# Norm denominators moved from ScalarE square root to a GpSimd power, and a deeper software pipeline across blocks in the FP4 feed-forward stage

A Trainium2 kernel in Tile, reviewed for correctness before it was run.

## The reference

~~~python
import numpy as np
import jax
import jax.numpy as jnp
def _softmax(x, axis=-1):
    return jax.nn.softmax(x, axis=axis)
def _gelu(x):
    return jax.nn.gelu(x, approximate=True)
def _silu(x):
    return jax.nn.silu(x)
def _sigmoid(x):
    return jax.nn.sigmoid(x)
def _layernorm(x, axis=-1, eps=1e-05):
    m = jnp.mean(x, axis=axis, keepdims=True)
    v = jnp.var(x, axis=axis, keepdims=True)
    return (x - m) / jnp.sqrt(v + eps)
def _scatter_add(tgt, idx, src, axis=0):
    return tgt.at[idx].add(src)
def _segment_sum(src, seg, n):
    return jax.ops.segment_sum(src, seg, n)
kernel_name = 'mk_seq_postln_d2_jaxref_r4_7ae0bc'
def setup_inputs(seed: int=0):
    np.random.seed(seed)
    _w = jnp.asarray
    def _L0_attn_setup():
        import jax, jax.numpy as jnp
        import numpy as np
        B, T, C, H = (4, 1024, 512, 16)
        Dh = C // H
        def _feature_map(x):
            return jax.nn.elu(x) + 1.0
        key = jax.random.key(seed)
        ks = jax.random.split(key, 7)
        s = 0.02
        return {'x': jax.random.normal(ks[0], (B, T, C), dtype=jnp.float32), 'cos': jax.random.uniform(ks[1], (T, Dh), dtype=jnp.float32), 'sin': jax.random.uniform(ks[2], (T, Dh), dtype=jnp.float32), 'Wq': jax.random.normal(ks[3], (C, C), dtype=jnp.float32) * s, 'Wk': jax.random.normal(ks[4], (C, C), dtype=jnp.float32) * s, 'Wv': jax.random.normal(ks[5], (C, C), dtype=jnp.float32) * s, 'Wo': jax.random.normal(ks[6], (C, C), dtype=jnp.float32) * s}
    _L0_attn_in = _L0_attn_setup()
    def _L0_ffn_setup():
        import jax, jax.numpy as jnp
        import numpy as np
        _FP4_LUT = jnp.array([0.0, 0.5, 1.0, 1.5, 2.0, 3.0, 4.0, 6.0, -0.0, -0.5, -1.0, -1.5, -2.0, -3.0, -4.0, -6.0], dtype=jnp.float32)
        GROUP_SIZE = 128
        EPS = 1e-06
        def _dequant_fp4(packed_i32, scales_f16, group_size):
            out_f, in_p = packed_i32.shape
            w = packed_i32.astype(jnp.uint32)
            shifts = jnp.arange(8, dtype=jnp.uint32) * 4
            nib = w[:, :, None] >> shifts & jnp.uint32(15)
            vals = _FP4_LUT[nib.astype(jnp.int32)].reshape(out_f, in_p * 8)
            s = scales_f16.astype(jnp.float32).T
            s_full = jnp.repeat(s, group_size, axis=1)
            return vals * s_full
        key = jax.random.key(seed)
        k1, k2, k3, k4, k5 = jax.random.split(key, 5)
        B, S, H, I = (4, 512, 512, 1408)
        x = jax.random.normal(k1, (B, S, H), dtype=jnp.float32)
        gate_up_packed = jax.random.randint(k2, (2 * I, H // 8), 0, 2147483647, dtype=jnp.int32)
        gate_up_scales = jax.random.uniform(k3, (H // GROUP_SIZE, 2 * I), dtype=jnp.float32).astype(jnp.float16)
        down_packed = jax.random.randint(k4, (H, I // 8), 0, 2147483647, dtype=jnp.int32)
        down_scales = jax.random.uniform(k5, (I // GROUP_SIZE, H), dtype=jnp.float32).astype(jnp.float16)
        return {'x': x, 'gate_up_packed': gate_up_packed, 'gate_up_scales': gate_up_scales, 'down_packed': down_packed, 'down_scales': down_scales}
    _L0_ffn_in = _L0_ffn_setup()
    def _L1_attn_setup():
        import jax, jax.numpy as jnp
        import numpy as np
        from jax import lax
        B, L, H = (2, 1024, 512)
        NH = 16
        DK = H // NH
        C = 64
        EPS = 1e-05
        N_LAYER = 24
        def _gla_chunk(q, k, v, gf):
            b, Ls, dk = q.shape
            dv = v.shape[-1]
            n = Ls // C
            qc = q.reshape(b, n, C, dk).transpose(1, 0, 2, 3)
            kc = k.reshape(b, n, C, dk).transpose(1, 0, 2, 3)
            vc = v.reshape(b, n, C, dv).transpose(1, 0, 2, 3)
            gc = gf.reshape(b, n, C, dk).transpose(1, 0, 2, 3)
            Bc = jnp.cumsum(gc, axis=2)
            tril = jnp.tril(jnp.ones((C, C), bool))
            def step(S, inp):
                qh, kh, vh, Bh = inp
                Blast = Bh[:, -1, :]
                D = Bh[:, :, None, :] - Bh[:, None, :, :]
                A = jnp.einsum('bid,bjd,bijd->bij', qh, kh, jnp.exp(D))
                A = jnp.where(tril, A, 0.0)
                o_intra = jnp.einsum('bij,bjv->biv', A, vh)
                o_inter = jnp.einsum('bid,bdv->biv', qh * jnp.exp(Bh), S)
                kd = kh * jnp.exp(Blast[:, None, :] - Bh)
                S_new = S * jnp.exp(Blast)[..., None] + jnp.einsum('bjd,bjv->bdv', kd, vh)
                return (S_new, o_intra + o_inter)
            S0 = jnp.zeros((b, dk, dv), q.dtype)
            _, o = lax.scan(step, S0, (qc, kc, vc, Bc))
            return o.transpose(1, 0, 2, 3).reshape(b, Ls, dv)
        key = jax.random.key(seed)
        ks = jax.random.split(key, 7)
        std = 0.02
        return {'hidden_states': jax.random.normal(ks[0], (B, L, H), jnp.float32), 'Wq': jax.random.normal(ks[1], (DK, H), jnp.float32) * std, 'Wk': jax.random.normal(ks[2], (DK, H), jnp.float32) * std, 'Wog': jax.random.normal(ks[3], (H, H), jnp.float32) * std, 'Wig': jax.random.normal(ks[4], (H, H), jnp.float32) * std, 'Wo': jax.random.normal(ks[5], (H, H), jnp.float32) * (std / np.sqrt(2 * N_LAYER)), 'g_norm_w': jnp.ones((H,), jnp.float32)}
    _L1_attn_in = _L1_attn_setup()
    def _L1_ffn_setup():
        import jax, jax.numpy as jnp
        import numpy as np
        B, S, D, DFF = (4, 1024, 512, 2048)
        CAPACITY_FACTOR = 0.5
        K = int(CAPACITY_FACTOR * S)
        key = jax.random.key(seed)
        ks = jax.random.split(key, 5)
        hidden_states = jax.random.normal(ks[0], (B, S, D), dtype=jnp.float32)
        router_weight = jax.random.normal(ks[1], (D,), dtype=jnp.float32) * 0.02
        router_bias = jnp.zeros((1,), dtype=jnp.float32)
        w1 = jax.random.normal(ks[2], (D, DFF), dtype=jnp.float32) * (1.0 / np.sqrt(D))
        b1 = jnp.zeros((DFF,), dtype=jnp.float32)
        w2 = jax.random.normal(ks[3], (DFF, D), dtype=jnp.float32) * (1.0 / np.sqrt(DFF))
        b2 = jnp.zeros((D,), dtype=jnp.float32)
        return {'hidden_states': hidden_states, 'router_weight': router_weight, 'router_bias': router_bias, 'w1': w1, 'b1': b1, 'w2': w2, 'b2': b2}
    _L1_ffn_in = _L1_ffn_setup()
    _d = {'L0_attn_x': _L0_attn_in['x'], 'L0_attn_cos': _L0_attn_in['cos'], 'L0_attn_sin': _L0_attn_in['sin'], 'L0_attn_Wq': _L0_attn_in['Wq'], 'L0_attn_Wk': _L0_attn_in['Wk'], 'L0_attn_Wv': _L0_attn_in['Wv'], 'L0_attn_Wo': _L0_attn_in['Wo'], 'L0_ffn_gate_up_packed': _L0_ffn_in['gate_up_packed'], 'L0_ffn_gate_up_scales': _L0_ffn_in['gate_up_scales'], 'L0_ffn_down_packed': _L0_ffn_in['down_packed'], 'L0_ffn_down_scales': _L0_ffn_in['down_scales'], 'L1_attn_Wq': _L1_attn_in['Wq'], 'L1_attn_Wk': _L1_attn_in['Wk'], 'L1_attn_Wog': _L1_attn_in['Wog'], 'L1_attn_Wig': _L1_attn_in['Wig'], 'L1_attn_Wo': _L1_attn_in['Wo'], 'L1_attn_g_norm_w': _L1_attn_in['g_norm_w'], 'L1_ffn_router_weight': _L1_ffn_in['router_weight'], 'L1_ffn_router_bias': _L1_ffn_in['router_bias'], 'L1_ffn_w1': _L1_ffn_in['w1'], 'L1_ffn_b1': _L1_ffn_in['b1'], 'L1_ffn_w2': _L1_ffn_in['w2'], 'L1_ffn_b2': _L1_ffn_in['b2']}
    _x0 = _d['L0_attn_x']
    _d['L0_attn_x'] = jax.random.normal(jax.random.fold_in(jax.random.key(seed), 1), (2, 1024, 512), dtype=_x0.dtype)
    del _x0
    return _d
def reference(L0_attn_x, L0_attn_cos, L0_attn_sin, L0_attn_Wq, L0_attn_Wk, L0_attn_Wv, L0_attn_Wo, L0_ffn_gate_up_packed, L0_ffn_gate_up_scales, L0_ffn_down_packed, L0_ffn_down_scales, L1_attn_Wq, L1_attn_Wk, L1_attn_Wog, L1_attn_Wig, L1_attn_Wo, L1_attn_g_norm_w, L1_ffn_router_weight, L1_ffn_router_bias, L1_ffn_w1, L1_ffn_b1, L1_ffn_w2, L1_ffn_b2):
    def _L0_attn_ref(x, cos, sin, Wq, Wk, Wv, Wo):
        import jax, jax.numpy as jnp
        import numpy as np
        B, T, C, H = (4, 1024, 512, 16)
        Dh = C // H
        def _feature_map(x):
            return jax.nn.elu(x) + 1.0
        b, t, c = x.shape
        h, dh = (H, c // H)
        def proj(W):
            y = jnp.einsum('btc,oc->bto', x, W)
            return y.reshape(b, t, h, dh).transpose(0, 2, 1, 3)
        q = _feature_map(proj(Wq))
        k = _feature_map(proj(Wk))
        v = proj(Wv)
        kv = jnp.einsum('bhtd,bhte->bhde', k, v)
        z = 1.0 / (jnp.einsum('bhtd,bhd->bht', q, k.sum(axis=2)) + 1e-06)
        out = jnp.einsum('bhtd,bhde,bht->bhte', q, kv, z)
        out = out.transpose(0, 2, 1, 3).reshape(b, t, c)
        return jnp.einsum('btc,oc->bto', out, Wo)
    def _L0_ffn_ref(x, gate_up_packed, gate_up_scales, down_packed, down_scales):
        import jax, jax.numpy as jnp
        import numpy as np
        _FP4_LUT = jnp.array([0.0, 0.5, 1.0, 1.5, 2.0, 3.0, 4.0, 6.0, -0.0, -0.5, -1.0, -1.5, -2.0, -3.0, -4.0, -6.0], dtype=jnp.float32)
        GROUP_SIZE = 128
        EPS = 1e-06
        def _dequant_fp4(packed_i32, scales_f16, group_size):
            out_f, in_p = packed_i32.shape
            w = packed_i32.astype(jnp.uint32)
            shifts = jnp.arange(8, dtype=jnp.uint32) * 4
            nib = w[:, :, None] >> shifts & jnp.uint32(15)
            vals = _FP4_LUT[nib.astype(jnp.int32)].reshape(out_f, in_p * 8)
            s = scales_f16.astype(jnp.float32).T
            s_full = jnp.repeat(s, group_size, axis=1)
            return vals * s_full
        I = gate_up_packed.shape[0] // 2
        w_gu = _dequant_fp4(gate_up_packed, gate_up_scales, GROUP_SIZE)
        w_down = _dequant_fp4(down_packed, down_scales, GROUP_SIZE)
        gate_up = jnp.einsum('bsh,oh->bso', x, w_gu)
        gate, up = (gate_up[..., :I], gate_up[..., I:])
        h = jax.nn.silu(gate) * up
        y = jnp.einsum('bsi,hi->bsh', h, w_down)
        rms = jnp.sqrt(jnp.mean(y * y, axis=-1, keepdims=True) + EPS)
        return y / rms
    def _L1_attn_ref(hidden_states, Wq, Wk, Wog, Wig, Wo, g_norm_w):
        import jax, jax.numpy as jnp
        import numpy as np
        from jax import lax
        B, L, H = (2, 1024, 512)
        NH = 16
        DK = H // NH
        C = 64
        EPS = 1e-05
        N_LAYER = 24
        def _gla_chunk(q, k, v, gf):
            b, Ls, dk = q.shape
            dv = v.shape[-1]
            n = Ls // C
            qc = q.reshape(b, n, C, dk).transpose(1, 0, 2, 3)
            kc = k.reshape(b, n, C, dk).transpose(1, 0, 2, 3)
            vc = v.reshape(b, n, C, dv).transpose(1, 0, 2, 3)
            gc = gf.reshape(b, n, C, dk).transpose(1, 0, 2, 3)
            Bc = jnp.cumsum(gc, axis=2)
            tril = jnp.tril(jnp.ones((C, C), bool))
            def step(S, inp):
                qh, kh, vh, Bh = inp
                Blast = Bh[:, -1, :]
                D = Bh[:, :, None, :] - Bh[:, None, :, :]
                A = jnp.einsum('bid,bjd,bijd->bij', qh, kh, jnp.exp(D))
                A = jnp.where(tril, A, 0.0)
                o_intra = jnp.einsum('bij,bjv->biv', A, vh)
                o_inter = jnp.einsum('bid,bdv->biv', qh * jnp.exp(Bh), S)
                kd = kh * jnp.exp(Blast[:, None, :] - Bh)
                S_new = S * jnp.exp(Blast)[..., None] + jnp.einsum('bjd,bjv->bdv', kd, vh)
                return (S_new, o_intra + o_inter)
            S0 = jnp.zeros((b, dk, dv), q.dtype)
            _, o = lax.scan(step, S0, (qc, kc, vc, Bc))
            return o.transpose(1, 0, 2, 3).reshape(b, Ls, dv)
        x = hidden_states
        q = jax.nn.softmax(x @ Wq.T, axis=-1)
        k = jax.nn.sigmoid(x @ Wk.T)
        v = x
        gf = jax.nn.log_sigmoid(-k)
        o = _gla_chunk(q, k, v, gf)
        go = o @ Wog.T + x @ Wig.T
        on = o * lax.rsqrt(jnp.mean(o * o, axis=-1, keepdims=True) + EPS) * g_norm_w
        o = on * (go * jax.nn.sigmoid(go))
        return o @ Wo.T
    def _L1_ffn_ref(hidden_states, router_weight, router_bias, w1, b1, w2, b2):
        import jax, jax.numpy as jnp
        import numpy as np
        B, S, D, DFF = (4, 1024, 512, 2048)
        CAPACITY_FACTOR = 0.5
        K = int(CAPACITY_FACTOR * S)
        b, s, d = hidden_states.shape
        scores = jnp.einsum('bsd,d->bs', hidden_states, router_weight) + router_bias[0]
        top_scores, indices = jax.lax.top_k(scores, K)
        weights = jax.nn.sigmoid(top_scores)
        selected = jnp.take_along_axis(hidden_states, indices[:, :, None], axis=1)
        h = jax.nn.gelu(jnp.einsum('bkd,df->bkf', selected, w1) + b1)
        processed = jnp.einsum('bkf,fd->bkd', h, w2) + b2
        weighted = processed * weights[:, :, None]
        flat = hidden_states.reshape(b * s, d)
        flat_idx = (indices + jnp.arange(b)[:, None] * s).reshape(-1)
        out = flat.at[flat_idx].add(weighted.reshape(b * K, d))
        return out.reshape(b, s, d)
    x = L0_attn_x
    x = _layernorm(x + _L0_attn_ref(x, L0_attn_cos, L0_attn_sin, L0_attn_Wq, L0_attn_Wk, L0_attn_Wv, L0_attn_Wo), axis=-1)
    x = _layernorm(x + _L0_ffn_ref(x, L0_ffn_gate_up_packed, L0_ffn_gate_up_scales, L0_ffn_down_packed, L0_ffn_down_scales), axis=-1)
    x = _layernorm(x + _L1_attn_ref(x, L1_attn_Wq, L1_attn_Wk, L1_attn_Wog, L1_attn_Wig, L1_attn_Wo, L1_attn_g_norm_w), axis=-1)
    x = _layernorm(x + _L1_ffn_ref(x, L1_ffn_router_weight, L1_ffn_router_bias, L1_ffn_w1, L1_ffn_b1, L1_ffn_w2, L1_ffn_b2), axis=-1)
    return x
_drawn_inputs = setup_inputs
def setup_inputs(seed=0):
    import zlib
    import numpy as np
    out = dict(_drawn_inputs(seed))
    spreads = {'L1_attn_g_norm_w': (1.0, 0.6), 'L1_ffn_b1': (0.0, 0.542), 'L1_ffn_b2': (0.0, 0.365)}
    factors = {'L0_attn_Wq': 8.0,
     'L0_attn_Wk': 8.0,
     'L0_attn_Wv': 6.115,
     'L0_attn_Wo': 6.081,
     'L1_attn_Wq': 8.0,
     'L1_attn_Wk': 8.0,
     'L1_attn_Wog': 4.808,
     'L1_attn_Wig': 2.831}
    for name, (base, spread) in spreads.items():
        noise = np.random.default_rng([zlib.crc32(name.encode()), seed]).standard_normal(out[name].shape)
        drawn = base * np.exp(spread * noise) if base else spread * noise
        out[name] = jnp.asarray(drawn.astype(out[name].dtype))
    for name, factor in factors.items():
        out[name] = (out[name] * factor).astype(out[name].dtype)
    return out
~~~

## The kernel before

This version passed the check below.

~~~python
from contextlib import ExitStack
import numpy as np
import concourse.bass as bass
import concourse.tile as tile
from concourse import mybir
from concourse._compat import with_exitstack
F32 = mybir.dt.float32
F32R = mybir.dt.float32r
F16 = mybir.dt.float16
BF16 = mybir.dt.bfloat16
I32 = mybir.dt.int32
AF = mybir.ActivationFunctionType
ALU = mybir.AluOpType
AX = mybir.AxisListType
PSUM = bass.MemoryType.PSUM
DRAM = bass.MemoryType.DRAM
P = 128
B, T, C = 2, 1024, 512
NB = 4
KC = C // P
I_FF = 1408
NI = I_FF // P
DFF = 2048
NF = DFF // P
TOPK = 512
CH = 64
FG = 2 * NI
CODE = -(1 << 31) + 0x0E000000
UNIT = 2.0**14
def _constants():
    t = np.arange(P)
    tt, ii = t[:, None], t[None, :]
    same = (tt // CH) == (ii // CH)
    mid = (ii // CH) * CH + CH // 2 - 1
    e1 = np.where(same & (tt > mid) & (tt <= ii), 1.0, 0.0)
    e1 -= np.where(same & (tt > ii) & (tt <= mid), 1.0, 0.0)
    e2 = np.where(ii < CH, (tt > ii) & (tt < CH), (tt >= CH) & (tt <= ii)) * 1.0
    e3 = (tt <= ii) * 1.0
    parts = {
        "ident": np.eye(P),
        "cm": -np.concatenate([e1, -e1, e2, e3], axis=1),
        "suf": -1.0 * (tt > ii),
        "caus": same & (tt <= ii),
        "tril": ii < tt,
        "heads": np.concatenate([(tt // 32) == (ii // 32), (tt // 32) == np.arange(4)[None, :]], axis=1),
        "one": np.ones((P, 1)),
        "eps5": np.full((P, 1), 1e-5),
        "eps6": np.full((P, 1), 1e-6),
        "eps5q": np.full((P, 1), 1e-5 / 4),
    }
    at, n = {}, 0
    for name, a in parts.items():
        at[name] = (n, a.shape[1])
        n += a.shape[1]
    table = np.concatenate([np.asarray(a, np.float32) for a in parts.values()], axis=1)
    shift = (28 - 4 * (t % 8)).astype(np.int32)[:, None]
    return table, at, shift
_TABLE, _AT, _SHIFT = _constants()
@with_exitstack
def body(ctx: ExitStack, tc: tile.TileContext, a: dict, out: bass.AP):
    nc = tc.nc
    cpool = ctx.enter_context(tc.tile_pool(name="const", bufs=1))
    xpool = ctx.enter_context(tc.tile_pool(name="x", bufs=1))
    xtp = ctx.enter_context(tc.tile_pool(name="xT", bufs=3))
    wpool = ctx.enter_context(tc.tile_pool(name="w", bufs=1))
    sp = ctx.enter_context(tc.tile_pool(name="small", bufs=3))
    pmm = ctx.enter_context(tc.tile_pool(name="pmm", bufs=4, space=PSUM))
    pacc = ctx.enter_context(tc.tile_pool(name="pacc", bufs=4, space=PSUM))
    dram = ctx.enter_context(tc.tile_pool(name="dram", bufs=1, space=DRAM))
    def mm_bank(name):
        return pmm.tile([P, 512], F32, tag="mm", name=name)
    def acc_bank(name):
        return pacc.tile([P, 512], F32, tag="acc", name=name)
    table = cpool.tile([P, _TABLE.shape[1]], F32, name="table")
    nc.scalar.dma_start(out=table, in_=a["table"])
    def const(name):
        at, n = _AT[name]
        return table[:, at : at + n]
    ident = const("ident")
    wa0 = wpool.tile([P, 4, KC, C], F32, tag="A", name="wa0")
    Wq, Wk, Wv, Wo = (wa0[:, i] for i in range(4))
    x_t = [xpool.tile([P, 4, C], F32, tag=f"x{i}", name=f"x{i}") for i in range(NB)]
    def load_w(dst, name):
        nc.sync.dma_start(out=dst, in_=a[name].rearrange("(k p) o -> p k o", p=P))
    def load_xT(blk):
        t = xtp.tile([P, KC, 512], F32, tag="xT", name=f"x0T{blk}")
        nc.sync.dma_start(
            out=t, in_=a["xT"][:, blk * 512 : (blk + 1) * 512].rearrange("(k p) t -> p k t", p=P)
        )
        return t
    load_w(Wk, "WkT")
    xT = {0: load_xT(0)}
    load_w(Wv, "WvT")
    xT[1] = load_xT(1)
    load_w(Wq, "WqT")
    load_w(Wo, "WoT")
    for blk in range(NB):
        nc.scalar.dma_start(
            out=x_t[blk], in_=a["x"][blk * 512 : (blk + 1) * 512, :].rearrange("(c p) d -> p c d", p=P)
        )
    shift = cpool.tile([P, 1], I32, name="shift")
    nc.scalar.dma_start(out=shift, in_=a["shift"])
    gw = cpool.tile([P, KC], F32, name="gw")
    nc.scalar.dma_start(out=gw, in_=a["gw"])
    b1 = cpool.tile([P, NF], F32, name="b1")
    nc.scalar.dma_start(out=b1, in_=a["b1"])
    rw = cpool.tile([P, C], F32, name="rw")
    nc.scalar.dma_start(out=rw, in_=a["rw"].to_broadcast([P, C]))
    b2 = cpool.tile([P, C], F32, name="b2")
    nc.scalar.dma_start(out=b2, in_=a["b2"].to_broadcast([P, C]))
    rb = cpool.tile([P, 1], F32, name="rb")
    nc.scalar.dma_start(out=rb, in_=a["rb"].to_broadcast([P, 1]))
    wqk = cpool.tile([P, KC, 64], F32, name="wqk")
    nc.scalar.dma_start(out=wqk[:, :, 0:32], in_=a["W1qT"].rearrange("(k p) o -> p k o", p=P))
    nc.scalar.dma_start(out=wqk[:, :, 32:64], in_=a["W1kT"].rearrange("(k p) o -> p k o", p=P))
    def layernorm(x, mv, eps="eps5"):
        n = x.shape[1]
        rs = sp.tile([P, 4], F32, tag="rs", name="rs")
        nc.scalar.activation(rs[:, :n], mv[:, :, 1], AF.Sqrt, bias=const(eps))
        nc.vector.reciprocal(rs[:, :n], rs[:, :n])
        for i in range(n):
            nc.vector.tensor_scalar(x[:, i], x[:, i], mv[:, i, 0:1], rs[:, i : i + 1], ALU.subtract, ALU.mult)
    def row_stats(mv, x):
        st = sp.tile([P, 6], F32, tag="st", name="st")
        nc.vector.bn_stats(st, x)
        nc.vector.bn_aggr(mv, st)
    def transposed(x, name):
        pt = mm_bank(name)
        for k in range(KC):
            nc.tensor.transpose(pt[:, k * P : (k + 1) * P], x[:, k * P : (k + 1) * P], ident)
        return pt
    def transpose_block(blk, name):
        t = xtp.tile([P, KC, 512], F32, tag="xT", name=name)
        for i in range(4):
            pt = transposed(x_t[blk][:, i], f"{name}p")
            nc.scalar.copy(t[:, :, i * P : (i + 1) * P], pt.rearrange("p (k t) -> p k t", k=KC))
        return t
    def split_block(blk, name, pool):
        hi = xtp.tile([P, KC, 512], F32R, tag="xT", name=f"{name}h")
        lo = pool.tile([P, KC, 512], F32R, tag="lo", name=f"{name}l")
        for i in range(4):
            pt = transposed(x_t[blk][:, i], f"{name}p").rearrange("p (k t) -> p k t", k=KC)
            cut = slice(i * P, (i + 1) * P)
            nc.scalar.copy(hi[:, :, cut], pt)
            nc.vector.tensor_sub(lo[:, :, cut], pt, hi[:, :, cut].bitcast(F32))
        return hi, lo
    def project(ps, lhs, w, start=True, stop=True):
        for k in range(KC):
            nc.tensor.matmul(ps, lhs[:, k], w[:, k], start=start and k == 0, stop=stop and k == KC - 1)
    fp4 = ctx.enter_context(ExitStack())
    wfp4 = fp4.enter_context(tc.tile_pool(name="wfp4", bufs=1))
    wgu = wfp4.tile([P, KC, 2 * I_FF], F32R, name="wgu")
    wdn = wfp4.tile([P, NI, C], F32, name="wdn")
    gus = wfp4.tile([KC * FG, P], F16, name="gus")
    nc.scalar.dma_start(out=gus, in_=a["gus"].rearrange("k (f p) -> (k f) p", p=P))
    s1 = ctx.enter_context(ExitStack())
    wk = s1.enter_context(tc.tile_pool(name="s1", bufs=2))
    dq = s1.enter_context(tc.tile_pool(name="dq", bufs=2))
    def unpack(dst, packed, scales, n):
        pk = dq.tile([P, 704], I32, tag="pk", name="pk")[:, :n]
        src = bass.AP(packed.tensor, packed.offset, [packed.ap[0], (0, 8), packed.ap[1]])
        nc.sync.dma_start(out=pk, in_=src)
        nc.vector.tensor_scalar(pk, pk, shift, 3, ALU.logical_shift_left, ALU.arith_shift_right)
        nc.vector.tensor_scalar(pk, pk, CODE, None, ALU.bitwise_and)
        half = pk.bitcast(F16).rearrange("p (n two) -> p n two", two=2)[:, :, 1]
        if scales is None:
            nc.gpsimd.tensor_scalar(dst, half, UNIT, None, ALU.mult)
        else:
            sc = dq.tile([P, C], F16, tag="sc", name="sc")[:, :n]
            nc.sync.dma_start(out=sc, in_=scales.to_broadcast([P, n]))
            nc.vector.scalar_tensor_tensor(dst, half, UNIT, sc, ALU.mult, ALU.mult)
    def unpacking():
        n = 704
        for j in range(2 * I_FF // n):
            cut = slice(j * n, (j + 1) * n)
            for g in range(KC):
                yield wgu[:, g, cut], a["gu"][16 * g : 16 * (g + 1), cut], None, n
        for g in range(NI):
            yield wdn[:, g], a["dn"][16 * g : 16 * (g + 1), :], a["dns"][g : g + 1, :], C
    to_unpack = unpacking()
    def unpack_some(n):
        for _ in range(n):
            job = next(to_unpack, None)
            if job is not None:
                unpack(*job)
    def elu1(dst, ps):
        e = wk.tile([P, C], F32, tag="e", name="e")
        nc.vector.tensor_scalar_min(e, ps, 0.0)
        nc.scalar.activation(e, e, AF.Exp)
        nc.vector.scalar_tensor_tensor(dst, ps, 0.0, e, ALU.max, ALU.add)
    for b in range(B):
        kv = [acc_bank(f"kv{b}_{c}") for c in range(KC)]
        pending = None
        def add_kv(i, k, v):
            for c in range(KC):
                nc.tensor.matmul(
                    kv[c][:, : P + 1], k[:, c * P : (c + 1) * P], v[:, c], start=i == 0, stop=i == 7
                )
        for i in range(8):
            lhs = xT[2 * b + i // 4][:, :, (i % 4) * P : (i % 4 + 1) * P]
            kp, vp = mm_bank("kp"), mm_bank("vp")
            project(kp, lhs, Wk)
            project(vp, lhs, Wv)
            if pending is not None:
                add_kv(*pending)
            k = wk.tile([P, C], F32, tag="k", name="k")
            elu1(k, kp)
            v = wk.tile([P, KC, P + 1], F32, tag="v", name="v")
            nc.gpsimd.memset(v[:, :, P : P + 1], 1.0)
            nc.scalar.copy(v[:, :, :P], vp.rearrange("p (c e) -> p c e", c=KC))
            pending = (i, k, v)
            unpack_some(1)
        add_kv(*pending)
        kvm = wk.tile([P, KC, P + 4], F32, tag="kvm", name="kvm", bufs=1)
        heads = const("heads")
        for c in range(KC):
            nc.vector.tensor_mul(kvm[:, c, :P], kv[c][:, :P], heads[:, :P])
            nc.vector.tensor_scalar_mul(kvm[:, c, P:], heads[:, P:], kv[c][:, P : P + 1])
        for j in range(2):
            blk = 2 * b + j
            qT = []
            for c in range(KC):
                qp = mm_bank("qp")
                for k in range(KC):
                    nc.tensor.matmul(
                        qp, Wq[:, k, c * P : (c + 1) * P], xT[blk][:, k], start=k == 0, stop=k == KC - 1
                    )
                q = wk.tile([P, 512], F32, tag="q", name="q", bufs=4)
                elu1(q, qp)
                qT.append(q)
            if blk < 2:
                xT[blk + 2] = load_xT(blk + 2)
            mv = sp.tile([P, 4, 2], F32, tag="mv", name="mv")
            for i in range(4):
                oz = wk.tile([P, KC, 4, 32], F32, tag="oz", name="oz")
                for h in range(2):
                    num = mm_bank("num")[:, : 2 * (P + 4)].rearrange("p (c e) -> p c e", c=2)
                    for c in range(2):
                        nc.tensor.matmul(
                            num[:, c], qT[2 * h + c][:, i * P : (i + 1) * P], kvm[:, 2 * h + c], start=True, stop=True
                        )
                    z = sp.tile([P, 2, 4], F32, tag="z", name="z")
                    nc.vector.tensor_scalar_add(z, num[:, :, P:], 1e-6)
                    nc.vector.reciprocal(z, z)
                    nc.vector.tensor_mul(
                        oz[:, 2 * h : 2 * h + 2],
                        num[:, :, :P].rearrange("p c (h e) -> p c h e", h=4),
                        z.unsqueeze(3).to_broadcast([P, 2, 4, 32]),
                    )
                pt = transposed(oz.rearrange("p c h e -> p (c h e)"), "ozT")
                oT = wk.tile([P, KC, P], F32, tag="oT", name="oT")
                nc.scalar.copy(oT.rearrange("p k t -> p (k t)"), pt)
                ao = acc_bank("ao")
                project(ao, oT, Wo)
                x = x_t[blk][:, i]
                nc.vector.tensor_add(x, ao, x)
                row_stats(mv[:, i], x)
                unpack_some(1)
            layernorm(x_t[blk], mv)
    unpack_some(1000)
    s1.close()
    w1 = wpool.tile([P, KC, DFF], F32, tag="A", name="w1")
    nc.sync.dma_start(out=w1, in_=a["w1"].rearrange("(k p) f -> p k f", p=P))
    with tc.tile_pool(name="s2", bufs=2) as wk2:
        sg = wk2.tile([KC * FG, P], F32, name="sg", bufs=1)
        nc.vector.tensor_copy(sg, gus)
        pg = mm_bank("pg")
        nc.tensor.transpose(pg[:, : KC * FG], sg, ident[: KC * FG, : KC * FG])
        scale = wk2.tile([P, KC * FG], F32, name="scale", bufs=1)
        nc.scalar.copy(scale, pg[:, : KC * FG])
        def scaled_sum(f, parts, name):
            acc = wk2.tile([P, 512], F32, tag=name, name=name)
            for k in range(KC):
                ps = mm_bank(f"{name}p")
                for x in parts:
                    nc.tensor.matmul(
                        ps, wgu[:, k, f * P : (f + 1) * P], x[:, k], start=x is parts[0], stop=x is parts[1]
                    )
                s = scale[:, k * FG + f : k * FG + f + 1]
                if k == 0:
                    nc.scalar.activation(acc, ps, AF.Copy, scale=s)
                else:
                    nc.vector.scalar_tensor_tensor(acc, ps, s, acc, ALU.mult, ALU.add)
            return acc
        for blk in range(NB):
            parts = split_block(blk, "x1T", wk2)
            yp = [acc_bank(f"yp{i}") for i in range(4)]
            pending = None
            def add_y(f, h, part):
                for i in part:
                    nc.tensor.matmul(yp[i], h[:, i * P : (i + 1) * P], wdn[:, f], start=f == 0, stop=f == NI - 1)
            for f in range(NI):
                gate = scaled_sum(f, parts, "gate")
                if pending is not None:
                    add_y(*pending, (0, 1))
                up = scaled_sum(NI + f, parts, "up")
                if pending is not None:
                    add_y(*pending, (2, 3))
                g = wk2.tile([P, 512], F32, tag="g", name="g")
                nc.scalar.activation(g, gate, AF.Silu)
                h = wk2.tile([P, 512], F32, tag="h2", name="h", bufs=3)
                nc.vector.tensor_mul(h, up, g)
                pending = (f, h)
            add_y(*pending, range(4))
            ms = sp.tile([P, 4], F32, tag="ms", name="ms")
            for i in range(4):
                sq = wk2.tile([P, C], F32, tag="sq", name="sq")
                nc.scalar.activation(sq, yp[i], AF.Square, accum_out=ms[:, i : i + 1])
            nc.scalar.activation(ms, ms, AF.Sqrt, bias=const("eps6"), scale=1.0 / C)
            nc.vector.reciprocal(ms, ms)
            mv = sp.tile([P, 4, 2], F32, tag="mv", name="mv")
            for i in range(4):
                x = x_t[blk][:, i]
                nc.vector.scalar_tensor_tensor(x, yp[i], ms[:, i : i + 1], x, ALU.mult, ALU.add)
                row_stats(mv[:, i], x)
            layernorm(x_t[blk], mv)
    fp4.close()
    w34 = ctx.enter_context(tc.tile_pool(name="w34", bufs=1))
    wa1 = w34.tile([P, 3, KC, C], F32, name="wa1")
    for i, name in enumerate(("WogT", "WigT", "W1oT")):
        load_w(wa1[:, i], name)
    Wog, Wig, W1o = (wa1[:, i] for i in range(3))
    w2 = w34.tile([P, NF, C], F32, name="w2")
    nc.sync.dma_start(out=w2, in_=a["w2"].rearrange("(f p) d -> p f d", p=P))
    picked = [dram.tile([TOPK, C], F32, name=f"picked{b}") for b in range(B)]
    processed = [dram.tile([TOPK, C], F32, name=f"processed{b}") for b in range(B)]
    score = [cpool.tile([P, 8], F32, name=f"score{b}") for b in range(B)]
    index = [cpool.tile([P, 8], I32, name=f"index{b}") for b in range(B)]
    weight = [cpool.tile([P, 8], F32, name=f"weight{b}") for b in range(B)]
    def gla(b, wk):
        xT = [transpose_block(2 * b + g, "x2T") for g in range(2)]
        lp = mm_bank("lp")
        for i in range(8):
            for k in range(KC):
                nc.tensor.matmul(
                    lp[:, i * 64 : (i + 1) * 64],
                    xT[i // 4][:, k, (i % 4) * P : (i % 4 + 1) * P],
                    wqk[:, k],
                    start=k == 0,
                    stop=k == KC - 1,
                )
        lg = lp.rearrange("p (i d) -> p i d", d=64)
        q = wk.tile([P, 8, 32], F32, tag="q3", name="q3", bufs=1)
        k = wk.tile([P, 8, 32], F32, tag="k3", name="k3", bufs=1)
        l = wk.tile([P, 8, 32], F32, tag="l3", name="l3", bufs=1)
        red = sp.tile([P, 8], F32, tag="red", name="red")
        nc.vector.tensor_reduce(red, lg[:, :, :32], AX.X, ALU.max)
        nc.vector.tensor_sub(q, lg[:, :, :32], red.unsqueeze(2).to_broadcast([P, 8, 32]))
        nc.scalar.activation(k, lg[:, :, 32:], AF.Sigmoid)
        nc.scalar.activation(q, q, AF.Exp)
        nc.scalar.activation(l, k, AF.Exp)
        nc.scalar.activation(l, l, AF.Ln, bias=const("one"))
        den = sp.tile([P, 8], F32, tag="den", name="den")
        nc.vector.tensor_reduce(den, q, AX.X, ALU.add)
        nc.vector.reciprocal(den, den)
        nc.vector.tensor_mul(q, q, den.unsqueeze(2).to_broadcast([P, 8, 32]))
        ep = mm_bank("ep")
        nc.tensor.matmul(ep[:, :256], const("suf"), l.rearrange("p i d -> p (i d)"), start=True, stop=True)
        ks = wk.tile([P, 8, 32], F32, tag="ks", name="ks", bufs=1)
        nc.scalar.activation(ks.rearrange("p i d -> p (i d)"), ep[:, :256], AF.Exp)
        nc.vector.tensor_mul(ks, ks, k)
        kd = wk.tile([P, 8, 4, 32], F32, tag="kd", name="kd", bufs=1)
        nc.gpsimd.tensor_copy(kd, ks.unsqueeze(2).to_broadcast([P, 8, 4, 32]))
        l4 = wk.tile([P, 8, 4, 32], F32, tag="l4", name="l4", bufs=1)
        nc.gpsimd.tensor_copy(l4, l.unsqueeze(2).to_broadcast([P, 8, 4, 32]))
        dp = mm_bank("dp")
        for i in range(8):
            nc.tensor.matmul(
                dp[:, i : i + 1], l4[:, i].rearrange("p r d -> p (r d)"), const("one"), start=True, stop=True
            )
        decay = sp.tile([P, 8], F32, tag="decay", name="decay")
        nc.scalar.activation(decay, dp[:, :8], AF.Exp, scale=-1.0)
        S = None
        for g in range(2):
            blk = 2 * b + g
            part = slice(4 * g, 4 * g + 4)
            def flat(x):
                return x[:, part].rearrange("p i d -> p (i d)")
            cp = mm_bank("cp")
            nc.tensor.matmul(cp, flat(l), const("cm"), start=True, stop=True)
            ex = wk.tile([P, 512], F32, tag="ex", name="ex")
            nc.scalar.activation(ex, cp, AF.Exp)
            tp = mm_bank("tp")
            nc.tensor.transpose(tp[:, :P], flat(q), ident)
            nc.tensor.transpose(tp[:, P : 2 * P], flat(k), ident)
            qp, kp = tp[:, :P], tp[:, P : 2 * P]
            qm = wk.tile([P, P], F32, tag="qm", name="qm")
            km = wk.tile([P, P], F32, tag="km", name="km")
            qk = wk.tile([P, P], F32, tag="qk", name="qk")
            qi = wk.tile([P, P], F32, tag="qi", name="qi")
            nc.vector.tensor_mul(qm, qp, ex[:, :P])
            nc.vector.tensor_mul(km, kp, ex[:, P : 2 * P])
            nc.vector.tensor_mul(qk[:, :CH], kp[:, :CH], ex[:, 256 : 256 + CH])
            nc.vector.tensor_mul(qk[:, CH:], qp[:, CH:], ex[:, 256 + CH : 384])
            nc.vector.tensor_mul(qi, qp, ex[:, 384:])
            o = wk.tile([P, 4, C], F32, tag="o", name="o", bufs=1)
            ms = sp.tile([P, 4], F32, tag="ms", name="ms3")
            for i in range(4):
                t = 4 * g + i
                v = x_t[blk][:, i]
                rows = slice(32 * i, 32 * i + 32)
                sc = mm_bank("sc")
                nc.tensor.matmul(sc[:, :P], km[rows], qm[rows], start=True, stop=True)
                nc.tensor.matmul(sc[:CH, P : P + CH], qk[rows, :CH], qk[rows, CH:], start=True, stop=True)
                A = wk.tile([P, P], F32, tag="A3", name="A3")
                nc.vector.tensor_mul(A, sc[:, :P], const("caus"))
                nc.vector.tensor_copy(A[:CH, CH:], sc[:CH, P : P + CH])
                op = acc_bank("op")
                if S is not None:
                    nc.tensor.matmul(op, qi[rows], S[rows], start=True, stop=False)
                nc.tensor.matmul(op, A, v, start=S is None, stop=True)
                if t < 7:
                    up = mm_bank("up3")
                    nc.tensor.matmul(up, kd[:, t].rearrange("p r d -> p (r d)"), v, start=True, stop=True)
                    Sn = wk.tile([P, C], F32, tag="S", name="S")
                    if S is None:
                        nc.vector.tensor_copy(Sn, up)
                    else:
                        nc.vector.scalar_tensor_tensor(Sn, S, decay[:, t : t + 1], up, ALU.mult, ALU.add)
                    S = Sn
                nc.scalar.copy(o[:, i], op)
                sq = wk.tile([P, C], F32, tag="sq3", name="sq3")
                nc.scalar.activation(sq, op, AF.Square, accum_out=ms[:, i : i + 1])
            nc.scalar.activation(ms, ms, AF.Sqrt, bias=const("eps5"), scale=1.0 / C)
            nc.vector.reciprocal(ms, ms)
            mv = sp.tile([P, 4, 2], F32, tag="mv", name="mv")
            for i in range(4):
                pt = transposed(o[:, i], "oT3")
                oT = wk.tile([P, KC, P], F32, tag="oT3", name="oT3")
                nc.scalar.copy(oT.rearrange("p k t -> p (k t)"), pt)
                go = acc_bank("go")
                project(go, xT[g][:, :, i * P : (i + 1) * P], Wig, stop=False)
                project(go, oT, Wog, start=False)
                u = wk.tile([P, C], F32, tag="u", name="u")
                nc.scalar.activation(u, go, AF.Silu)
                nc.vector.scalar_tensor_tensor(u, o[:, i], ms[:, i : i + 1], u, ALU.mult, ALU.mult)
                pt = transposed(u, "uT")
                uT = wk.tile([P, KC, P], F32, tag="uT", name="uT")
                nc.vector.tensor_mul(
                    uT, pt.rearrange("p (k t) -> p k t", k=KC), gw.unsqueeze(2).to_broadcast([P, KC, P])
                )
                ao = acc_bank("ao3")
                project(ao, uT, W1o)
                x = x_t[blk][:, i]
                nc.vector.tensor_add(x, ao, x)
                row_stats(mv[:, i], x)
            layernorm(x_t[blk], mv)
            for i in range(4):
                sq = wk.tile([P, C], F32, tag="sq3", name="sq3")
                nc.vector.scalar_tensor_tensor(
                    sq, x_t[blk][:, i], 1.0, rw, ALU.mult, ALU.mult,
                    accum_out=score[b][:, 4 * g + i : 4 * g + i + 1],
                )
        nc.vector.tensor_scalar_add(score[b], score[b], rb)
    def route(b, wk):
        s = score[b]
        row = wk.tile([P, T], F32, tag="row", name="row", bufs=1)
        for h in range(2):
            rp = mm_bank("rp")
            for i in range(4):
                col = s[:, 4 * h + i : 4 * h + i + 1]
                nc.tensor.transpose(rp[:, i * P : (i + 1) * P], col.to_broadcast([P, P]), ident)
            nc.scalar.copy(row[:, h * 512 : (h + 1) * 512], rp)
        cnt = wk.tile([P, 8, 3], F32, tag="cnt", name="cnt", bufs=1)
        nc.gpsimd.memset(cnt, 0.0)
        for i in range(8):
            col = s[:, i : i + 1]
            cmp = wk.tile([P, T], BF16, tag="sq3", name="cmp")
            if i:
                nc.vector.tensor_scalar(
                    cmp[:, : i * P], row[:, : i * P], col, None, ALU.is_ge, ALU.add, accum_out=cnt[:, i, 0:1]
                )
            nc.vector.tensor_scalar(
                cmp[:, i * P :], row[:, i * P :], col, None, ALU.is_gt, ALU.add, accum_out=cnt[:, i, 1:2]
            )
            nc.vector.scalar_tensor_tensor(
                cmp[:, :P], row[:, i * P : (i + 1) * P], col, const("tril"), ALU.is_equal, ALU.mult,
                accum_out=cnt[:, i, 2:3],
            )
        rank = sp.tile([P, 8], F32, tag="rank", name="rank")
        nc.vector.tensor_reduce(rank, cnt, AX.X, ALU.add)
        nc.vector.tensor_copy(index[b], rank)
        nc.scalar.activation(weight[b], s, AF.Sigmoid)
        nc.vector.tensor_scalar_mul(weight[b], weight[b], 0.5)
        nc.vector.scalar_tensor_tensor(weight[b], rank, float(TOPK), weight[b], ALU.is_lt, ALU.mult)
        for i in range(8):
            nc.gpsimd.indirect_dma_start(
                out=picked[b][:, :],
                out_offset=bass.IndirectOffsetOnAxis(ap=index[b][:, i : i + 1], axis=0),
                in_=x_t[2 * b + i // 4][:, i % 4],
                in_offset=None,
                bounds_check=TOPK - 1,
                oob_is_err=False,
            )
    def ffn(b, wk):
        xs = wk.tile([P, 4, C], F32, tag="o", name="xs", bufs=1)
        nc.sync.dma_start(out=xs, in_=picked[b].rearrange("(c p) d -> p c d", p=P))
        xsT = xtp.tile([P, KC, 512], F32, tag="xT", name="xsT")
        for i in range(4):
            pt = transposed(xs[:, i], "xsTp")
            nc.scalar.copy(xsT[:, :, i * P : (i + 1) * P], pt.rearrange("p (k t) -> p k t", k=KC))
        yp = [acc_bank(f"zp{i}") for i in range(4)]
        pending = None
        def add_y(f, h):
            for i in range(4):
                nc.tensor.matmul(yp[i], h[:, i * P : (i + 1) * P], w2[:, f], start=f == 0, stop=f == NF - 1)
        for f in range(NF):
            hp = mm_bank("hp")
            for k in range(KC):
                nc.tensor.matmul(hp, w1[:, k, f * P : (f + 1) * P], xsT[:, k], start=k == 0, stop=k == KC - 1)
            if pending is not None:
                add_y(*pending)
            h = wk.tile([P, 512], F32, tag="u", name="h4")
            nc.scalar.activation(h, hp, AF.Gelu_apprx_tanh, bias=b1[:, f : f + 1])
            pending = (f, h)
        add_y(*pending)
        for i in range(4):
            y = wk.tile([P, C], F32, tag="uT", name="y")
            nc.vector.tensor_add(y, yp[i], b2)
            nc.sync.dma_start(out=processed[b][i * P : (i + 1) * P, :], in_=y)
    def combine(b, wk):
        for g in range(2):
            blk = 2 * b + g
            mv = sp.tile([P, 4, 2], F32, tag="mv", name="mv")
            for i in range(4):
                t = 4 * g + i
                y = wk.tile([P, C], F32, tag="oT3", name="back")
                nc.gpsimd.memset(y, 0.0)
                nc.gpsimd.indirect_dma_start(
                    out=y[:, :],
                    out_offset=None,
                    in_=processed[b][:, :],
                    in_offset=bass.IndirectOffsetOnAxis(ap=index[b][:, t : t + 1], axis=0),
                    bounds_check=TOPK - 1,
                    oob_is_err=False,
                )
                x = x_t[blk][:, i]
                nc.vector.scalar_tensor_tensor(x, y, weight[b][:, t : t + 1], x, ALU.mult, ALU.add)
                row_stats(mv[:, i], x)
            layernorm(x_t[blk], mv, "eps5q")
            nc.sync.dma_start(
                out=out[blk * 512 : (blk + 1) * 512, :].rearrange("(c p) d -> p c d", p=P), in_=x_t[blk]
            )
    with tc.tile_pool(name="s34", bufs=2) as wk:
        for b in range(B):
            gla(b, wk)
            route(b, wk)
        for b in range(B):
            ffn(b, wk)
            combine(b, wk)
def kernel(**inputs):
    import concourse.bacc as bacc
    from concourse.bass_utils import run_bass_kernel_spmd
    def get(name):
        return np.asarray(inputs[name])
    def turned(name):
        return np.ascontiguousarray(get(name).T)
    x = get("L0_attn_x").reshape(B * T, C)
    arrays = {
        "x": np.ascontiguousarray(x),
        "xT": np.ascontiguousarray(x.T),
        "WqT": turned("L0_attn_Wq"),
        "WkT": turned("L0_attn_Wk"),
        "WvT": turned("L0_attn_Wv"),
        "WoT": turned("L0_attn_Wo"),
        "gu": turned("L0_ffn_gate_up_packed"),
        "gus": np.ascontiguousarray(get("L0_ffn_gate_up_scales")),
        "dn": turned("L0_ffn_down_packed"),
        "dns": np.ascontiguousarray(get("L0_ffn_down_scales")),
        "W1qT": turned("L1_attn_Wq"),
        "W1kT": turned("L1_attn_Wk"),
        "WogT": turned("L1_attn_Wog"),
        "WigT": turned("L1_attn_Wig"),
        "W1oT": turned("L1_attn_Wo"),
        "gw": np.ascontiguousarray(get("L1_attn_g_norm_w").reshape(KC, P).T),
        "rw": get("L1_ffn_router_weight").reshape(1, C),
        "rb": get("L1_ffn_router_bias").reshape(1, 1),
        "w1": np.ascontiguousarray(get("L1_ffn_w1")),
        "b1": np.ascontiguousarray(get("L1_ffn_b1").reshape(NF, P).T),
        "w2": np.ascontiguousarray(get("L1_ffn_w2")),
        "b2": get("L1_ffn_b2").reshape(1, C),
        "table": _TABLE,
        "shift": _SHIFT,
    }
    nc = bacc.Bacc("TRN2", target_bir_lowering=False, num_devices=1)
    aps = {
        name: nc.dram_tensor(f"in_{name}", v.shape, mybir.dt.from_np(v.dtype), kind="ExternalInput").ap()
        for name, v in arrays.items()
    }
    out = nc.dram_tensor("out", (B * T, C), F32, kind="ExternalOutput").ap()
    with tile.TileContext(nc) as tc:
        body(tc, aps, out)
    r = run_bass_kernel_spmd(nc, [{f"in_{name}": v for name, v in arrays.items()}], core_ids=[0])
    return r.results[0]["out"].reshape(B, T, C)
~~~

## The change

The change takes the square root off ScalarE. Every layernorm and RMS denominator becomes an add of epsilon on VectorE followed by a power of -0.5 on GpSimd, so ScalarE switches activation tables less often. In the FP4 feed-forward stage, the down-projection matmuls trail the gate and up products by two steps instead of one. The transposes and hi/lo split of the next block are spread over steps 4, 6, 8 and 10 of the current block, so TensorE does not stall at block borders.

~~~diff
--- before.py
+++ after.py
@@ -25,8 +25,9 @@
 TOPK = 512
 CH = 64
 FG = 2 * NI
 CODE = -(1 << 31) + 0x0E000000
+LAG = 2
 UNIT = 2.0**14
 def _constants():
     t = np.arange(P)
     tt, ii = t[:, None], t[None, :]
@@ -43,11 +44,9 @@
         "caus": same & (tt <= ii),
         "tril": ii < tt,
         "heads": np.concatenate([(tt // 32) == (ii // 32), (tt // 32) == np.arange(4)[None, :]], axis=1),
         "one": np.ones((P, 1)),
-        "eps5": np.full((P, 1), 1e-5),
-        "eps6": np.full((P, 1), 1e-6),
-        "eps5q": np.full((P, 1), 1e-5 / 4),
+        "mhalf": np.full((P, 4), -0.5),
     }
     at, n = {}, 0
     for name, a in parts.items():
         at[name] = (n, a.shape[1])
@@ -112,15 +111,18 @@
     nc.scalar.dma_start(out=rb, in_=a["rb"].to_broadcast([P, 1]))
     wqk = cpool.tile([P, KC, 64], F32, name="wqk")
     nc.scalar.dma_start(out=wqk[:, :, 0:32], in_=a["W1qT"].rearrange("(k p) o -> p k o", p=P))
     nc.scalar.dma_start(out=wqk[:, :, 32:64], in_=a["W1kT"].rearrange("(k p) o -> p k o", p=P))
-    def layernorm(x, mv, eps="eps5"):
+    def layernorm(x, mv, eps=1e-5):
         n = x.shape[1]
         rs = sp.tile([P, 4], F32, tag="rs", name="rs")
-        nc.scalar.activation(rs[:, :n], mv[:, :, 1], AF.Sqrt, bias=const(eps))
-        nc.vector.reciprocal(rs[:, :n], rs[:, :n])
+        nc.vector.tensor_scalar_add(rs[:, :n], mv[:, :, 1], eps)
+        nc.gpsimd.tensor_tensor(rs[:, :n], rs[:, :n], const("mhalf")[:, :n], ALU.pow)
         for i in range(n):
             nc.vector.tensor_scalar(x[:, i], x[:, i], mv[:, i, 0:1], rs[:, i : i + 1], ALU.subtract, ALU.mult)
+    def inverse_rms(ms, eps):
+        nc.vector.tensor_scalar(ms, ms, 1.0 / C, eps, ALU.mult, ALU.add)
+        nc.gpsimd.tensor_tensor(ms, ms, const("mhalf"), ALU.pow)
     def row_stats(mv, x):
         st = sp.tile([P, 6], F32, tag="st", name="st")
         nc.vector.bn_stats(st, x)
         nc.vector.bn_aggr(mv, st)
@@ -134,17 +136,15 @@
         for i in range(4):
             pt = transposed(x_t[blk][:, i], f"{name}p")
             nc.scalar.copy(t[:, :, i * P : (i + 1) * P], pt.rearrange("p (k t) -> p k t", k=KC))
         return t
-    def split_block(blk, name, pool):
-        hi = xtp.tile([P, KC, 512], F32R, tag="xT", name=f"{name}h")
-        lo = pool.tile([P, KC, 512], F32R, tag="lo", name=f"{name}l")
-        for i in range(4):
-            pt = transposed(x_t[blk][:, i], f"{name}p").rearrange("p (k t) -> p k t", k=KC)
-            cut = slice(i * P, (i + 1) * P)
-            nc.scalar.copy(hi[:, :, cut], pt)
-            nc.vector.tensor_sub(lo[:, :, cut], pt, hi[:, :, cut].bitcast(F32))
-        return hi, lo
+    def split_tiles(pool):
+        return xtp.tile([P, KC, 512], F32R, tag="xT", name="x1Th"), pool.tile([P, KC, 512], F32R, tag="lo", name="x1Tl")
+    def split_quarter(parts, blk, i):
+        hi, lo = (t[:, :, i * P : (i + 1) * P] for t in parts)
+        pt = transposed(x_t[blk][:, i], "x1Tp").rearrange("p (k t) -> p k t", k=KC)
+        nc.scalar.copy(hi, pt)
+        nc.vector.tensor_sub(lo, pt, hi.bitcast(F32))
     def project(ps, lhs, w, start=True, stop=True):
         for k in range(KC):
             nc.tensor.matmul(ps, lhs[:, k], w[:, k], start=start and k == 0, stop=stop and k == KC - 1)
     fp4 = ctx.enter_context(ExitStack())
@@ -281,34 +281,43 @@
                     nc.scalar.activation(acc, ps, AF.Copy, scale=s)
                 else:
                     nc.vector.scalar_tensor_tensor(acc, ps, s, acc, ALU.mult, ALU.add)
             return acc
+        parts = split_tiles(wk2)
+        for i in range(4):
+            split_quarter(parts, 0, i)
         for blk in range(NB):
-            parts = split_block(blk, "x1T", wk2)
+            coming = split_tiles(wk2) if blk + 1 < NB else None
             yp = [acc_bank(f"yp{i}") for i in range(4)]
-            pending = None
-            def add_y(f, h, part):
+            pending = []
+            def add_y(part):
+                f, h = pending[0]
                 for i in part:
                     nc.tensor.matmul(yp[i], h[:, i * P : (i + 1) * P], wdn[:, f], start=f == 0, stop=f == NI - 1)
+                if part[-1] == 3:
+                    pending.pop(0)
             for f in range(NI):
                 gate = scaled_sum(f, parts, "gate")
-                if pending is not None:
-                    add_y(*pending, (0, 1))
+                if len(pending) == LAG:
+                    add_y((0, 1))
                 up = scaled_sum(NI + f, parts, "up")
-                if pending is not None:
-                    add_y(*pending, (2, 3))
+                if len(pending) == LAG:
+                    add_y((2, 3))
                 g = wk2.tile([P, 512], F32, tag="g", name="g")
                 nc.scalar.activation(g, gate, AF.Silu)
-                h = wk2.tile([P, 512], F32, tag="h2", name="h", bufs=3)
+                h = wk2.tile([P, 512], F32, tag="h2", name="h", bufs=LAG + 1)
                 nc.vector.tensor_mul(h, up, g)
-                pending = (f, h)
-            add_y(*pending, range(4))
+                pending.append((f, h))
+                if coming is not None and f in (4, 6, 8, 10):
+                    split_quarter(coming, blk + 1, (f - 4) // 2)
+            while pending:
+                add_y((0, 1, 2, 3))
+            parts = coming
             ms = sp.tile([P, 4], F32, tag="ms", name="ms")
             for i in range(4):
                 sq = wk2.tile([P, C], F32, tag="sq", name="sq")
                 nc.scalar.activation(sq, yp[i], AF.Square, accum_out=ms[:, i : i + 1])
-            nc.scalar.activation(ms, ms, AF.Sqrt, bias=const("eps6"), scale=1.0 / C)
-            nc.vector.reciprocal(ms, ms)
+            inverse_rms(ms, 1e-6)
             mv = sp.tile([P, 4, 2], F32, tag="mv", name="mv")
             for i in range(4):
                 x = x_t[blk][:, i]
                 nc.vector.scalar_tensor_tensor(x, yp[i], ms[:, i : i + 1], x, ALU.mult, ALU.add)
@@ -420,10 +429,9 @@
                     S = Sn
                 nc.scalar.copy(o[:, i], op)
                 sq = wk.tile([P, C], F32, tag="sq3", name="sq3")
                 nc.scalar.activation(sq, op, AF.Square, accum_out=ms[:, i : i + 1])
-            nc.scalar.activation(ms, ms, AF.Sqrt, bias=const("eps5"), scale=1.0 / C)
-            nc.vector.reciprocal(ms, ms)
+            inverse_rms(ms, 1e-5)
             mv = sp.tile([P, 4, 2], F32, tag="mv", name="mv")
             for i in range(4):
                 pt = transposed(o[:, i], "oT3")
                 oT = wk.tile([P, KC, P], F32, tag="oT3", name="oT3")
@@ -536,9 +544,9 @@
                 )
                 x = x_t[blk][:, i]
                 nc.vector.scalar_tensor_tensor(x, y, weight[b][:, t : t + 1], x, ALU.mult, ALU.add)
                 row_stats(mv[:, i], x)
-            layernorm(x_t[blk], mv, "eps5q")
+            layernorm(x_t[blk], mv, 1e-5 / 4)
             nc.sync.dma_start(
                 out=out[blk * 512 : (blk + 1) * 512, :].rearrange("(c p) d -> p c d", p=P), in_=x_t[blk]
             )
     with tc.tile_pool(name="s34", bufs=2) as wk:
~~~

## The check

The check is the build for the chip, then a run in the instruction-level simulator with its race detector on. The run must end, and the outputs must be finite and agree with the reference within bounds. The ways it can end:

A. it passes
B. a data race: two accesses to the same memory (SBUF, PSUM or DRAM) that nothing orders, a PSUM bank conflict among them
C. a semaphore race: a wait that different increments can meet, or an increment or clear that is not ordered with a wait and can change what the wait sees
D. deadlock or hang: instructions wait on each other for ever, whether the build finds the cycle, the simulator stops, or the run times out
E. NaN or inf turns up in an output or on the way
F. wrong values: finite, but they differ from the reference by more than the check allows
G. a read of memory that was never written or still holds another tile's data, or an access out of bounds
H. the build refuses the kernel: no space, an operand or instruction that the hardware rules do not allow, or a check of the builder such as low-precision accumulation
I. the chip stops the program with an error

## The review, before the run

**SBUF space (tight).** The table loses three epsilon columns and gains four `mhalf` columns. It goes from 1160 to 1161 columns, which is 4640 to 4644 bytes, or 4672 after padding to 32.
- The fullest stage is `s34`. Constants take 10144, `x` 32768, `xT` 24576, `w` 32768, `small` 864, `w34` 57344 and `s34` itself 54368. The sum is 212832 bytes per partition.
- The Trainium skill's SBUF page gives about 208 KiB usable, or 212992. At most about 160 bytes remain, so it fits unless the builder reserves more than that.
- Stage `s2` needs about 208.8 kB; its tile sizes and `bufs` are unchanged, since `bufs=LAG + 1` is still 3.

**The power instruction.** `nc.gpsimd.tensor_tensor(rs[:, :n], rs[:, :n], const("mhalf")[:, :n], ALU.pow)` has fp32 [P, 4] operands, all in SBUF. This respects the rule in the Trainium skill's GPSIMD reference that this engine cannot reach PSUM.
- Shapes agree: `n` is 4 at every call, and `ms` and `mhalf` are both four wide.
- In place is safe because each element is read and written at one address on one core's partitions.
- No supplied page confirms that the builder accepts `pow` in this form. The use of a tensor exponent on GpSimd looks chosen for that engine.

**Ordering of the norm chain.** ScalarE writes `ms` through `accum_out`, VectorE scales and adds epsilon, GpSimd raises to the power, and VectorE reads `ms[:, i : i + 1]`. All accesses go through pool tiles, so Tile issues the cross-engine waits. `rs` follows the same path with `mv` from `bn_aggr`. Each tag has three slots.

**Down-projection lag.**
- At f=0 and f=1 nothing is added, and `pending` grows to two.
- From f=2, `add_y((0, 1))` does not pop because `part[-1]` is 1, so the length is still 2 when `add_y((2, 3))` runs and pops.
- After f=10 two entries remain, and the `while` loop drains both with `(0, 1, 2, 3)`.
- Each `yp[i]` therefore gets 11 matmuls in order 0 to 10, with `start` at 0 and `stop` at 10.
- After a pop one `h` is live, and the new one makes two, inside three slots.

**Prefetched split.**
- `(f - 4) // 2` gives quarters 0, 1, 2 and 3, all before block `blk + 1` begins.
- The source `x_t[blk + 1]` was normalised in stage one and is updated only at the end of its own block.
- The hi tiles need two of the three `xT` slots. The lo tile of block b+1 takes the slot of block b-1, whose last matmul precedes in program order.
- The last block makes no `coming` tiles and does not use `parts` again.
- `split_quarter` keeps the same shapes and F32R destinations as before, and `hi.bitcast(F32)` is the same slice.

**PSUM.** Four `mm` and four `acc` banks fill all eight. The transposes land in an `mm` bank, never in an open `yp` group. ScalarE and VectorE both read `pt`, but the subtraction depends on the copy's result. The next block's `yp` waits for Square and the residual add, neither of which needs later TensorE work.

**Deadlock.** GpSimd now mixes powers with memsets, unpack multiplies and indirect DMAs. Each power depends only on earlier statistics. In `combine`, the power follows its own block's gathers and precedes the next block's, so no cycle appears.

**Numerics.** Variance plus 1e-5 is positive, as is the mean square plus epsilon, so the power is finite. The constants match the old ones: 1e-5, 1e-6 and `1e-5 / 4`. Rounding changes by a few ulp. That could swap tokens at the rank-512 border only if two scores nearly tie, a risk the earlier version also carried.

Least trust goes to whether the builder takes `ALU.pow` on GpSimd, then to the last bytes of SBUF.

Chances: A 80%, B 2%, C 1%, D 3%, E 1%, F 3%, G 1%, H 8%, I 1%.

Forecast: A.

## The result

The version passed the check. It also gave the right result on a Trainium2 chip.

## An earlier try

An earlier version of this change was refused by the build:

~~~text
AssertionError: tensor_scalar on nc.gpsimd: op0=add and op1=pow must each be one of bypass, add, subtract, mult, max, min, is_equal, is_gt, is_ge, is_le, is_lt, the Pool engine's TENSOR_SCALAR op set (neuron-cc: NCC_IXCG966 "Instruction engine check failed (Pool)"; a bit-vector op pair is a Vector-engine-only form there, NCC_IBIR766). not_equal and the bit-vector ops run on nc.vector.tensor_scalar; divide, pow, mod and abs_max on neither engine's tensor_scalar
  line 598, in kernel: body(tc, aps, out)
  line 257, in body: layernorm(x_t[blk], mv)
  line 117, in layernorm: nc.gpsimd.tensor_scalar(rs[:, :n], mv[:, :, 1], eps, -0.5, ALU.add, ALU.pow)
~~~

From that version to this one:

~~~diff
--- before.py
+++ after.py
@@ -45,6 +45,7 @@
         "tril": ii < tt,
         "heads": np.concatenate([(tt // 32) == (ii // 32), (tt // 32) == np.arange(4)[None, :]], axis=1),
         "one": np.ones((P, 1)),
+        "mhalf": np.full((P, 4), -0.5),
     }
     at, n = {}, 0
     for name, a in parts.items():
@@ -114,12 +115,13 @@
     def layernorm(x, mv, eps=1e-5):
         n = x.shape[1]
         rs = sp.tile([P, 4], F32, tag="rs", name="rs")
-        nc.gpsimd.tensor_scalar(rs[:, :n], mv[:, :, 1], eps, -0.5, ALU.add, ALU.pow)
+        nc.vector.tensor_scalar_add(rs[:, :n], mv[:, :, 1], eps)
+        nc.gpsimd.tensor_tensor(rs[:, :n], rs[:, :n], const("mhalf")[:, :n], ALU.pow)
         for i in range(n):
             nc.vector.tensor_scalar(x[:, i], x[:, i], mv[:, i, 0:1], rs[:, i : i + 1], ALU.subtract, ALU.mult)
     def inverse_rms(ms, eps):
         nc.vector.tensor_scalar(ms, ms, 1.0 / C, eps, ALU.mult, ALU.add)
-        nc.gpsimd.tensor_scalar(ms, ms, -0.5, None, ALU.pow)
+        nc.gpsimd.tensor_tensor(ms, ms, const("mhalf"), ALU.pow)
     def row_stats(mv, x):
         st = sp.tile([P, 6], F32, tag="st", name="st")
         nc.vector.bn_stats(st, x)
~~~

## Why

**The power.** The earlier try fused the epsilon add and the power into `nc.gpsimd.tensor_scalar(rs[:, :n], mv[:, :, 1], eps, -0.5, ALU.add, ALU.pow)`. The build refused it, listing the operations the Pool engine's `tensor_scalar` takes and adding "divide, pow, mod and abs_max on neither engine's tensor_scalar". Moving that form to VectorE would therefore have met the same rule.

The passing version adds epsilon on VectorE and calls `nc.gpsimd.tensor_tensor(rs[:, :n], rs[:, :n], const("mhalf")[:, :n], ALU.pow)`. The exponent is now a tensor, the four -0.5 columns of the table. `inverse_rms` changes in the same way. The passing build settles that `pow` is allowed in this form.

**The order of the norm chain.** Around `inverse_rms`, ScalarE first fills `ms` through `accum_out`; inside it VectorE scales `ms` and adds epsilon and GpSimd raises it in place; afterwards VectorE reads `ms[:, i : i + 1]`. `rs` follows the same pattern, but starts from VectorE's `mv`. Both are pool tiles, so Tile places the waits between engines. The base is a variance or mean square plus a positive epsilon, so the power stays finite. The three constants match the old columns, `1e-5 / 4` included.

**The lag of two.** `if len(pending) == LAG` stays true for both halves of a trip, because `if part[-1] == 3` pops only after the second half.
- Trips 0 and 1 add nothing, and trips 2 to 10 add steps 0 to 8.
- `while pending:` adds steps 9 and 10, so each `yp[i]` gets eleven matmuls, with `start` at step 0 and `stop` at step 10.
- Draining once instead of in a loop would lose step 10 and its `stop`. Popping after the first half would make the second test false and leave steps 0 to 8 out of `yp[2]` and `yp[3]`. Neither slip was run.
- After the pop, one older `h` is pending when the new one is written. `bufs=LAG + 1` gives three slots, so the new write can proceed while the popped tile's matmuls finish.

**The split done ahead.** `NI` is 11, so `f in (4, 6, 8, 10)` is reached in full, and `(f - 4) // 2` gives quarters 0 to 3. Moving the list one step later, to 5, 7, 9 and 11, would never reach the last entry. The next block would then read columns of its tiles that were never written (not run).

The source `x_t[blk + 1]` was normalised in the first stage and is next changed at the end of its own block. The `xT` tag has three slots for two live hi tiles. The `lo` tag has two: block 2's lo tile is first written in block 1 at trip 4, after every matmul of block 0 that read the reused slot. The last block sets `coming` to `None` and skips the split.

**PSUM.** Each quarter transposes into an `mm` bank, while the open sums `yp` are in `acc` banks. The subtraction reads `hi`, so it follows the ScalarE copy of the same quarter.

**Space.** The table grew from 1160 to 1161 columns, 32 bytes after padding, in a stage already within a few hundred bytes of the limit. The passing build closes this.

The evidence does not settle how precise the power is, nor whether the change saves any time. No run leaves out one half of the change.

## On a chip

A simulator pass leaves open whether GpSimd's power on the chip is as accurate as the simulator's, which matters most for the scores that decide the top 512. The stated run on a Trainium2 chip gave the right result, which shows that it was accurate enough for the inputs used; it does not measure the power itself. No timing on the chip is shown.

## The review in hindsight

The forecast was right. What decided it was counting `pending` through all eleven trips, the four quarters against `NI`, and the slots of `h2`, `xT` and `lo`; each of these suspicions was closed by lines of the code.

The review also put its least trust in the right place: "whether the builder takes `ALU.pow` on GpSimd". The earlier try shows that this risk was real for a neighbouring form, since `tensor_scalar` with `pow` was refused. The code before the run could not settle it, and 8% for a refusal was fair.

One step lacked support: "Rounding changes by a few ulp." Nothing gives an error figure for the power. For the square root that was replaced, the Trainium skill's page "ScalarE: Activation LUTs" reports up to 58 ULP measured over [1,2), so the difference on a chip could be larger than a few. It did not affect the outcome.

## What to carry to other kernels

When arithmetic moves to another engine, check the operation against the exact instruction form, not only the engine: here `pow` was refused in `tensor_scalar` on GpSimd and accepted in `tensor_tensor` with a tensor exponent. When a software pipeline gets deeper, count the fill, steady and drain trips, and check that every sum gets its first and last step. When work for the next block is spread over loop trips, check that the chosen trips all lie inside the loop and cover every piece.
